# A change to a kernel

A Trainium2 kernel in raw Bass. Each change is traced through the code before it is run; then its result is given, and at the end why.

## The inputs

The reference program's inputs, by name, type and shape:

~~~text
x: float32 [32, 56, 128]
ctx_1024: float32 [32, 1500, 128]
L0_attn_w_qkv: float32 [384, 128]
L0_attn_w_proj: float32 [128, 128]
L0_attn_b_proj: float32 [128]
L0_xattn_wq: float32 [128, 128]
L0_xattn_wk: float32 [128, 128]
L0_xattn_wv: float32 [128, 128]
L0_xattn_w_proj: float32 [128, 128]
L0_xattn_b_proj: float32 [128]
L0_ffn_bn_gamma: float32 [128]
L0_ffn_bn_beta: float32 [128]
L0_ffn_w_q: float32 [2048, 128]
L0_ffn_keys_p: float32 [8, 32, 2, 128]
L0_ffn_down: float32 [8192, 128]
L0_ffn_up: float32 [8192, 128]
~~~

## The kernel

This version passes the check below. Parts that the changes do not touch are left out, as marked.

~~~python
import concourse.bass as bass
from concourse import mybir
from contextlib import ExitStack
F32 = mybir.dt.float32
F16 = mybir.dt.float16
U16 = mybir.dt.uint16
ALU = mybir.AluOpType
ACT = mybir.ActivationFunctionType
AX = mybir.AxisListType
B, T, C = 32, 56, 128
CTX = 1500
HEADS, HD = 16, 8
NH, NK, TOPK = 8, 32, 8
TP = 64
PAIRS = B // 2
AHEAD = 3
LOOPED = PAIRS - 2 * AHEAD
TOK = B * T
VW = 2 * HD + 2
ROWS = 125
NT = CTX // ROWS
BANK = 512
TG = 4
NG = NT // TG
TURNED = NG - 1
SPREAD = 112
RING = 4
TILE = 128
DUOS = TOK // (2 * TILE)
EXPERTS = NK * NK
U, V = 128, 8
HK = NH * TOPK
NCAND = 20
SPANS = ((0, 1, 8, 0), (1, 1, 4, 8), (2, 2, 2, 12), (4, 4, 1, 16))
LN_EPS = 1e-5
BN_EPS = 1e-5
W_UP = 16384.0
PACK_A = [("wq", C), ("wqs", C), ("wk", C), ("wks", C), ("ident", C), ("wv", C), ("cos", 2 * TP), ("sin", 2 * TP),
          ("slot", 4), ("bias1", C), ("wproj", C), ("xwq", C), ("xwk", C), ("xwv", C), ("xproj", C),
          ("bias2", C), ("gamma", 1), ("beta", 1)]
ROW_GROUPS = ((0, 2), (2, 8), (8, PAIRS))
PACK_B = [("keys", 2 * NH * NK), ("down", EXPERTS), ("up", EXPERTS)]
def columns(pack):
    at, out = 0, {}
    for name, n in pack:
        out[name] = (at, at + n)
        at += n
    return out, at
class Chain:
    def __init__(self, eng, sem):
        self.eng, self.sem, self.base, self.n = eng, sem, 0, 0
    def did(self, ins):
        ins.then_inc(self.sem, 1)
        self.n += 1
        return ins
    def wait(self, but=0):
        self.eng.wait_ge(self.sem, self.base + self.n - but)
    def wait_apart(self, stand, but=0):
        self.wait(but)
        self.eng.sem_inc(stand, 1)
    def enter(self, i, per_pass):
        self.start, self.per_pass = self.n, per_pass
        self.base = i * per_pass
    def leave(self, passes):
        assert self.n - self.start == self.per_pass, (self.n - self.start, self.per_pass)
        self.n, self.base = self.start + self.per_pass * passes, 0
def decoder_block(nc, x, zeros, ctx, ctx_t, pack_a, pack_b, pack_q, out):
# ... lines 68 to 70 left out
    with ExitStack() as stack:
        def sb(name, shape, dt=F32):
            return stack.enter_context(nc.sbuf_tensor(name, shape, dt))
        def sem(name):
            return stack.enter_context(nc.semaphore(name))
        KA = sb("KA", [128, na])
        KB = sb("KB", [128, nb])
        def wa(name):
            return KA[:, ca[name][0]:ca[name][1]]
        def wb(name):
            return KB[:, cb[name][0]:cb[name][1]]
        ident = wa("ident")
        XA = sb("XA", [128, 4 * PAIRS * C])
        def xpart(n):
            return XA[:, n * PAIRS * C:(n + 1) * PAIRS * C].rearrange("p (a c) -> p a c", c=C)
# ... lines 86 to 91 left out
        x2 = sb("x2", [128, PAIRS, C])
# ... lines 93 to 100 left out
        Wsim = sb("Wsim", [128, 2 * NH * NK])
        CTXF = 2 * NT * C
        ARENA = RING * CTXF + 2 * CTXF + 2 * CTX + NT * 128 + 1536
        AR = sb("AR", [128, ARENA])
        used = [0]
        def take(n):
            at = used[0]
            used[0] += n
            assert used[0] <= ARENA, (used[0], ARENA)
            return AR[:, at:at + n]
# ... lines 111 to 142 left out
        spare = sb("spare", [128, 2])
        xbn = sb("xbn", [128, 2, TILE])
        x2s = sb("x2s", [128, 2, TILE])
        val = sb("val", [128, 2, 2, NH, TOPK])
# ... lines 147 to 158 left out
        ev = sb("ev", [128, TILE], U16)
        w_hi = sb("w_hi", [128, TILE], F16)
        w_lo = sb("w_lo", [128, TILE], F16)
        pick_v = sb("pick_v", [128, V, TILE], F16)
        b_hi = sb("b_hi", [128, 2 * V, TILE], F16)
        b_lo = sb("b_lo", [128, 2 * V, TILE], F16)
        act_w = x2[:, :, :].rearrange("p a c -> p (a c)").rearrange("p (t v n) -> p t v n", t=2, v=V)
        iota_v = sb("iota_v", [128, V, TILE], U16)
        iota_u = sb("iota_u", [128, V], U16)
        iota_c = sb("iota_c", [128, NCAND, HK], U16)
        res = sb("res", [128, 2, C])
        PS = stack.enter_context(nc.psum_tensor("PS", [128, 8, BANK], F32))
        X_BANK = 5
        Q_BANKS = (0, 0, 0, 7)
        T_BANKS = ((3, 4), (5, 6), (3, 4))
        T_BANKS_0 = ((1, 2),) * 3
        P_BANKS = (5, 6, 3)
        TURNS = ((1, 0, 0), (1, 1, 1), (1, 2, 2), (0, 0, 4), (0, 1, 5), (0, 2, 6), (1, 3, 3), (0, 3, 0))
        def turned(p, g):
            return g + 1 if isinstance(p, int) and p == 0 else TURNED * p + (NG - TURNED + g + 1)
        def bank(n, a=0, b=BANK):
            return PS[:, n, a:b]
        s = {n: sem(n) for n in (
            "pads_in x_in0 x_in1 x_in2 ka_in ka2_in kb_in out_done ctx0 ctx1 ctx2 ctx3 "
            "dve pool apart apart_pool zeros_done folded fold_copied "
            "ln1_var ln1_std xc_ready xcT_psum xcT_ready qk_psum rope_ready rot_q_ready s1_half kx_ready bias_added "
            "s1_psum s1_read v_psum vx_ready p1_ready p1T_psum p1T_ready o1_psum att_ready attT_psum attT_ready "
            "y1_psum x1_done "
            "ln_var ln_std ln_done t_psum t_copied q2_psum q2_copied q2_ready "
            "cT_psum0 cT_psum1 cT_a cT_d cT_in0 cT_in1 s2_psum m2_ready p2_ready p2T_psum p2T_a p2T_d o2_psum o2_ready o2T_psum oT_ready y2_psum x2_done "
            "bn_var bn_std bn_ready h_psum h_done iota_done "
            "xbn_ready sim_psum sim_read best_ready weight_ready index_ready hit_ready cand_ready expert_ready "
            "x2s_ready ew_psum ew_copied ew_read eu8_ready first_u picks mix_psum bank_spread mix_copied mixed out_psum res_ready").split()}
        block = stack.enter_context(nc.Block())
        @block.sync
        def _(sp):
            sp.sem_inc(s["out_done"], 16)
            rows_out = out.rearrange("b t c -> (b t) c")
            for b in range(2):
                sp.dma_start(x0[b * TP + T:(b + 1) * TP, :, :], zeros).then_inc(s["pads_in"], 16)
            rows_in = x.rearrange("(a b) t c -> b t a c", b=2)
            def load_rows(n):
                half = slice(*ROW_GROUPS[n])
                for b in range(2):
                    sp.dma_start(x0[b * TP:b * TP + T, half, :], rows_in[b, :, half, :]).then_inc(s[f"x_in{n}"], 16)
            load_rows(0)
            load_rows(1)
            load_rows(2)
            sp.dma_start(KA[:, first_a:na], pack_a[:, first_a:na]).then_inc(s["ka2_in"], 16)
            sp.dma_start(KB[:, :], pack_b).then_inc(s["kb_in"], 16)
            def load(p, slot):
                src = ctx[bass.ds(2 * p, 2), :, :].rearrange("b (p t) c -> p b t c", t=NT)
                for a, z in ((0, SPREAD), (SPREAD, ROWS)):
                    sp.dma_start(ring[slot][a:z], src[a:z]).then_inc(s[f"ctx{slot}"], 16)
            for p in range(RING):
                load(p, p)
            sp.wait_ge(s["bias_added"], PAIRS)
            sp.dma_start(fwq, pack_q).then_inc(s["kb_in"], 16)
            def load_turned(p, par):
                sp.dma_start(ctxT[par][:, :, NG - 1, :], ctx_t[bass.ds(p, 1), :, :].rearrange("o c (b m) -> c (o b) m", b=2)).then_inc(s[f"cT_in{par}"], 16)
            sp.wait_ge(s["x1_done"], PAIRS)
            load_turned(1, 1)
            with sp.Fori(0, PAIRS // RING - 1) as i:
                for j in range(RING):
                    sp.wait_ge(s["s2_psum"], i * RING + (j + 1))
                    load_turned(i * RING + (j + 2), j % 2)
                    sp.wait_ge(s["o2_psum"], i * RING + (j + 1))
                    load((i + 1) * RING + j, j)
            for p in range(PAIRS - RING + 2, PAIRS):
                sp.wait_ge(s["s2_psum"], p - 1)
                load_turned(p, p % 2)
            with sp.Fori(0, DUOS) as i:
                sp.wait_ge(s["res_ready"], i + 2)
                sp.dma_start(rows_out[bass.ds(i * 2 * TILE, 2 * TILE), :].rearrange("(t p) c -> p t c", p=TILE),
                             res[:, :, :]).then_inc(s["out_done"], 16)
            sp.wait_ge(s["out_done"], 16 * DUOS + 16)
        @block.gpsimd
        def _(pool):
            ch = Chain(pool, s["pool"])
            for n in range(2):
# ... lines 239 to 247 left out
            pool.sem_inc(s["zeros_done"], 1)
            pool.wait_ge(s["ka_in"], 16)
            for name in ("pads_in", "x_in0", "x_in1", "x_in2"):
                pool.wait_ge(s[name], 32)
            def rotate(p, par):
                pool.wait_ge(s["rope_ready"], p + 1)
                pool.sem_inc(s["apart_pool"], 1)
                nc.gpsimd.tensor_tensor(rot_q[par], rope[:, 0:128], rope[:, 256:384], ALU.add).then_inc(s["rot_q_ready"], 1)
                nc.gpsimd.tensor_tensor(x1[:, bass.ds(p, 1), :], x0[:, bass.ds(p, 1), :],
                                        wa("bias1").rearrange("p (o c) -> p o c", o=1), ALU.add).then_inc(s["bias_added"], 1)
# ... lines 258 to 269 left out
            pool.sem_inc(s["iota_done"], 1)
            pool.wait_ge(s["q2_copied"], 1)
            for p in range(2):
                nc.gpsimd.tensor_copy(q2[p], q2T[:, p * 128:(p + 1) * 128]).then_inc(s["q2_ready"], 1)
            pool.wait_ge(s["q2_copied"], 4)
            with pool.Fori(0, PAIRS // 2 - 1) as i:
                for j in range(2):
                    pool.wait_ge(s["s2_psum"], 2 * i + (j + 1))
                    pool.sem_inc(s["apart_pool"], 1)
                    nc.gpsimd.tensor_copy(q2[j], q2T[:, bass.ds((2 * i + 2 + j) * 128, 128)]).then_inc(s["q2_ready"], 1)
            def numbers(i, t):
                pool.wait_ge(s["index_ready"], 2 * i + (t + 1))
                pool.sem_inc(s["apart_pool"], 1)
                ch.did(nc.gpsimd.tensor_scalar(idf[:, t, 0], idx[:, t, 0], float(NK), 0.0, ALU.mult, ALU.add))
                ch.did(nc.gpsimd.tensor_copy(idf[:, t, 1], idx[:, t, 1]))
                ch.wait()
                for a0, na_, nb_, at in SPANS:
                    ch.did(nc.gpsimd.tensor_tensor(
                        cexp[:, at:at + na_ * nb_, t, :].rearrange("p (a b) h -> p a b h", b=nb_),
                        idf[:, t, 0, :, a0:a0 + na_].rearrange("p h (a o) -> p a o h", o=1).to_broadcast([128, na_, nb_, NH]),
                        idf[:, t, 1, :, 0:nb_].rearrange("p h (o b) -> p o b h", o=1).to_broadcast([128, na_, nb_, NH]), ALU.add))
            def experts(i, t):
                if t == 0:
                    pool.wait_ge(s["cand_ready"], 2 * i + 2)
                ch.wait()
                pool.wait_ge(s["hit_ready"], 2 * i + (t + 1))
                h4 = hit[:, :, t, :].rearrange("p c (h k) -> p c h k", h=NH)
                nc.gpsimd.tensor_tensor(h4, h4, cexp[:, :, t, :].rearrange("p c (h o) -> p c h o", o=1).to_broadcast([128, NCAND, NH, TOPK]),
                                        ALU.mult).then_inc(s["expert_ready"], 1)
            def mix(i, gated):
                pool.wait_ge(s["mix_copied"], i + 1)
                pool.wait_ge(s["h_done"], (V // 2) * (i + 1))
                if gated:
                    pool.wait_ge(s["cand_ready"], 2 * i + 5)
                pool.sem_inc(s["apart_pool"], 1)
                for t in range(2):
                    nc.gpsimd.tensor_tensor(act_w[:, t], act_w[:, t], gelu[:, :, bass.ds(i * 2 * TILE + t * TILE, TILE)], ALU.mult).then_inc(s["mixed"], 1)
            def round_ahead(i):
                for t in range(2):
                    numbers(i, t)
                    experts(i, t)
            round_ahead(0)
            round_ahead(1)
            def duo(i, ahead=True):
                mix(i - 1, ahead)
                if ahead:
                    round_ahead(i + 1)
# ... lines 317 to 323 left out
        def within(p):
            return not isinstance(p, int) or 0 <= p < PAIRS
        def after(p, n):
            return not isinstance(p, int) or p >= n
        def before(i, n):
            return not isinstance(i, int) or i + n < DUOS
        def at(p, n):
            return isinstance(p, int) and p == n
        def self_attention(eng, step, chain=None, per_pass=0):
            for p in range(-AHEAD, AHEAD):
                step(p, p % 2)
            with eng.Fori(0, LOOPED // 2) as i:
                if chain:
                    chain.enter(i, per_pass)
                for j in range(2):
                    step(2 * i + (AHEAD + j), (AHEAD + j) % 2)
            if chain:
                chain.leave(LOOPED // 2)
            for p in range(AHEAD + LOOPED, PAIRS + 2):
                step(p, p % 2)
        @block.scalar
        def _(act):
            act.dma_start(KA[:, 0:first_a], pack_a[:, 0:first_a]).then_inc(s["ka_in"], 16)
            def ctx_copies(p, par, groups=range(TURNED), banks=T_BANKS):
                for g in groups:
                    act.wait_ge(s["cT_psum1"], turned(p, g))
                    nc.scalar.activation(ctxT[par][:, 1, g, :], bank(banks[g][1], 0, TG * ROWS), ACT.Copy).then_inc(s["cT_a"], 1)
            def table_ahead(n, function):
                nc.scalar.activation(spare[:, n:n + 1], ident[:, 0:1], function)
            def first_deviations(n):
                half = slice(*ROW_GROUPS[n])
                act.wait_ge(s["ln1_var"], n + 1)
                nc.scalar.activation(rstd[:, half], veps[:, half], ACT.Sqrt).then_inc(s["ln1_std"], 1)
            first_deviations(0)
            act.sem_inc(s["res_ready"], 1)
            act.wait_ge(s["zeros_done"], 1)
            def softmax(p, par):
                act.wait_ge(s["s1_read"], p + 1)
                nc.scalar.activation(prob1[par][:, :, 0:T], prob1[par][:, :, 0:T], ACT.Exp, scale=HD ** -0.5).then_inc(s["p1_ready"], 1)
            def att_copy(p):
                act.wait_ge(s["attT_psum"], p + 1)
                nc.scalar.activation(attT, bank(7, 0, 128), ACT.Copy).then_inc(s["attT_ready"], 1)
            def values(p, par):
                act.wait_ge(s["v_psum"], p + 1)
                if after(p, 2):
                    act.wait_ge(s["o1_psum"], p - 1)
                for a in range(2):
                    r = slice(a * TP, (a + 1) * TP)
                    nc.scalar.activation(vx[par][r, :, :, a * HD:(a + 1) * HD], bank(5, 0, 128)[r].rearrange("p (b h d) -> p b h d", b=2, d=HD),
                                         ACT.Copy).then_inc(s["vx_ready"], 1)
            def row_copy(p, par):
                act.wait_ge(s["xcT_psum"], p + 1)
                nc.scalar.activation(xcT[par], bank(6, 256, 384), ACT.Copy).then_inc(s["xcT_ready"], 1)
            def prob_copy(p):
                for g in range(2):
                    act.wait_ge(s["p1T_psum"], 2 * p + (g + 1))
                    nc.scalar.activation(prob1T[:, 4 * g:4 * g + 4, :], bank(3 + g).rearrange("p (h n) -> p h n", h=4), ACT.Copy).then_inc(s["p1T_ready"], 1)
            def step(p, par):
                if within(p - 1):
                    softmax(p - 1, 1 - par)
                if at(p, PAIRS - 1):
                    deviations(0, PAIRS - 4, 1)
                    act.wait_ge(s["folded"], 2)
                    for n, dst in enumerate((A2, Wvp)):
                        nc.scalar.activation(dst[:, :], bank(0, n * 128, n * 128 + 128), ACT.Copy).then_inc(s["fold_copied"], 1)
                if at(p, PAIRS):
                    ctx_copies(0, 0, (0,), T_BANKS_0)
# ... lines 391 to 409 left out
            def deviations(p0, p1, n):
                act.wait_ge(s["ln_var"], n)
                nc.scalar.activation(rstd[:, p0:p1], veps[:, p0:p1], ACT.Sqrt).then_inc(s["ln_std"], 1)
            def rows_copy(g):
                act.wait_ge(s["t_psum"], g + 1)
                nc.scalar.activation(xl2T[:, g * BANK:(g + 1) * BANK], bank(X_BANK), ACT.Copy).then_inc(s["t_copied"], 1)
            def queries_copy(g):
                act.wait_ge(s["q2_psum"], g + 1)
                nc.scalar.activation(q2T[:, g * BANK:(g + 1) * BANK], bank(Q_BANKS[g]), ACT.Copy).then_inc(s["q2_copied"], 1)
            self_attention(act, step)
            def prob_copies(p):
                for g in (0, 2):
                    act.wait_ge(s["p2T_psum"], NG * p + (g + 1))
                    nc.scalar.activation(prob2T[0:ROWS, g * TG:(g + 1) * TG, :],
                                         bank(P_BANKS[g])[0:ROWS, :].rearrange("p (t n) -> p t n", t=TG),
                                         ACT.Copy).then_inc(s["p2T_a"], 1)
            def exps(p, par):
                act.wait_ge(s["m2_ready"], p + 1)
                nc.scalar.activation(prob2[par].rearrange("p (g m) -> p g m", g=NG), PS[:, 0:NG, 0:TG * ROWS], ACT.Exp,
                                     bias=nb2[:, 0:1], scale=0.25, accum_out=sum2[:, par:par + 1]).then_inc(s["p2_ready"], 1)
            def out_copy(p):
                act.wait_ge(s["o2T_psum"], p + 1)
                nc.scalar.activation(oT, bank(7, 128, 256), ACT.Copy).then_inc(s["oT_ready"], 1)
# ... lines 433 to 445 left out
            def step(p, par):
                out_copy(p - 1)
                ctx_copies(p + 1, 1 - par)
                prob_copies(p)
                exps(p + 1, 1 - par)
# ... lines 451 to 458 left out
            prob_copies(15)
            def token_copies(n0, n1):
                for n in range(n0, n1):
                    normal, g, b = TURNS[n]
                    act.wait_ge(s["t_psum"], 4 + n + 1)
                    nc.scalar.activation((xlT if normal else x2T)[:, g * 448:(g + 1) * 448].rearrange("p (a t) -> p a t", t=T),
                                         bank(b).rearrange("p (a t) -> p a t", t=TP)[:, :, 0:T], ACT.Copy).then_inc(s["t_copied"], 1)
            token_copies(0, 2)
            out_copy(15)
            token_copies(2, 6)
            deviations(PAIRS - 4, PAIRS, 4)
            token_copies(6, 7)
            act.wait_ge(s["bn_var"], 1)
            nc.scalar.activation(bsc[:, 1:2], bsc[:, 0:1], ACT.Sqrt).then_inc(s["bn_std"], 1)
            act.wait_ge(s["folded"], 3)
            nc.scalar.activation(Wsim[:, :], bank(7), ACT.Copy).then_inc(s["fold_copied"], 1)
            token_copies(7, 8)
            act.wait_ge(s["bn_ready"], 1)
            def normed(i, t):
                act.wait_ge(s["sim_psum"], 2 * i + (t + 1))
                nc.scalar.activation(xbn[:, t, :], xlT[:, bass.ds(i * 2 * TILE + t * TILE, TILE)], ACT.Identity,
                                     scale=bsc[:, 2:3], bias=bsc[:, 3:4]).then_inc(s["xbn_ready"], 1)
            def weights(i, t):
                act.wait_ge(s["best_ready"], 2 * i + (t + 1))
                if after(i, 1) and t == 0:
                    act.wait_ge(s["ew_psum"], i)
                nc.scalar.activation(weight[:, t, :].rearrange("p (h k) -> p h k", h=NH), best[:, t], ACT.Sigmoid).then_inc(s["weight_ready"], 1)
            def mix_copies(i):
                act.wait_ge(s["mix_psum"], i + 2)
                for b in range(4):
                    last = nc.scalar.activation(act_w[:, :, :, b * 32:(b + 1) * 32].rearrange("p t v n -> p (t v) n"),
                                                bank(b).rearrange("p (n w) -> p w n", w=2 * V), ACT.Copy, scale=1.0 / W_UP)
                last.then_inc(s["mix_copied"], 1)
            def rows(i):
                act.wait_ge(s["out_psum"], i + 1)
                act.wait_ge(s["out_done"], 16 * i + 16)
                nc.scalar.activation(res[:, :, :], bank(7, 0, 256).rearrange("p (t c) -> p t c", t=2), ACT.Copy).then_inc(s["res_ready"], 1)
            def residual(i):
                for t in range(2):
                    last = nc.scalar.activation(x2s[:, t, :], x2T[:, bass.ds(i * 2 * TILE + t * TILE, TILE)], ACT.Copy)
                last.then_inc(s["x2s_ready"], 1)
            def gelus(i):
                for r in range(V // 2):
                    act.wait_ge(s["h_psum"], (V // 2) * i + (r + 1))
                    nc.scalar.activation(gelu[:, 2 * r:2 * r + 2, bass.ds(i * 2 * TILE, 2 * TILE)],
                                         bank(6 + r % 2).rearrange("p (v n) -> p v n", v=2), ACT.Gelu).then_inc(s["h_done"], 1)
            def expert_copies(i):
                act.wait_ge(s["ew_psum"], i + 1)
                nc.scalar.activation(eT[:, :], bank(6, 0, 128), ACT.Copy)
                nc.scalar.activation(w_hi[:, :], bank(6, 128, 256), ACT.Copy, scale=W_UP).then_inc(s["ew_copied"], 1)
            def first_u(i):
                act.wait_ge(s["eu8_ready"], i + 1)
                nc.scalar.activation(pick_u[:, :, 0:V], eu8[:, :, :], ACT.Relu, scale=-1.0, bias=1.0).then_inc(s["first_u"], 1)
            def duo(i):
                if after(i, 1):
                    mix_copies(i - 1)
                if before(i, 2):
                    normed(i + 2, 0)
                expert_copies(i)
                if before(i, 1):
                    weights(i + 1, 0)
                if after(i, 1):
                    rows(i - 1)
                    residual(i)
                first_u(i)
                gelus(i)
                if before(i, 2):
                    normed(i + 2, 1)
                if before(i, 1):
                    weights(i + 1, 1)
            for n in range(2):
                for t in range(2):
                    normed(n, t)
            residual(0)
            for t in range(2):
                weights(0, t)
            duo(0)
            with act.Fori(0, (DUOS - 3) // 2) as i:
                for j in range(2):
                    duo(2 * i + (1 + j))
            duo(DUOS - 2)
            duo(DUOS - 1)
            rows(DUOS - 1)
        @block.vector
        def _(dve):
            ch = Chain(dve, s["dve"])
            def aggregates(p0, p1):
                ch.wait()
                for p in range(p0, p1):
                    ch.did(nc.vector.bn_aggr(mv[:, p, :], stats[:, p, :]))
            def variances(done, p0=0, p1=PAIRS):
                ch.wait()
                nc.vector.tensor_scalar_add(veps[:, p0:p1], mv[:, p0:p1, 1], LN_EPS).then_inc(s[done], 1)
            def pair_stats(src, p):
                ch.did(nc.vector.bn_stats(stats[:, bass.ds(p, 1), :].rearrange("p o c -> p (o c)"), src[:, bass.ds(p, 1), :].rearrange("p o c -> p (o c)")))
            def inverse(p0, p1):
                ch.did(nc.vector.reciprocal(rstd[:, p0:p1], rstd[:, p0:p1]))
                ch.wait()
            def layer_norm(src, p0, p1):
                for p in range(p0, p1):
                    last = nc.vector.tensor_scalar(xn_[:, p, :], src[:, p, :], mv[:, p, 0:1], rstd[:, p:p + 1], ALU.subtract, ALU.mult)
                    if p % 4 == 3 or p == p1 - 1:
                        last.then_inc(s["ln_done"], 1)
                    else:
                        last.then_inc(s["dve"], 1)
                        ch.n += 1
            def ctx_copies(p, par, groups=range(TURNED), banks=T_BANKS):
                for g in groups:
                    dve.wait_ge(s["cT_psum0"], turned(p, g))
                    nc.vector.tensor_copy(ctxT[par][:, 0, g, :], bank(banks[g][0], 0, TG * ROWS)).then_inc(s["cT_d"], 1)
            dve.wait_ge(s["pads_in"], 32)
            def first_norm(n):
                a, z = ROW_GROUPS[n]
                dve.wait_ge(s[f"x_in{n}"], 32)
                for p in range(a, z):
                    ch.did(nc.vector.bn_stats(stats[:, p, :], x0[:, p, :]))
                aggregates(a, z)
                variances("ln1_var", a, z)
            def first_inverse(n):
                dve.wait_ge(s["ln1_std"], n + 1)
                inverse(*ROW_GROUPS[n])
            first_norm(0)
            first_inverse(0)
            dve.wait_ge(s["ka_in"], 16)
            def normed(p, par):
                nc.vector.tensor_scalar(xc[par], x0[:, bass.ds(p, 1), :].rearrange("p o c -> p (o c)"), mv[:, bass.ds(p, 1), 0],
                                        rstd[:, bass.ds(p, 1)], ALU.subtract, ALU.mult).then_inc(s["xc_ready"], 1)
            def rotate(p, par):
                dve.wait_ge(s["qk_psum"], p + 1)
                if after(p, 1):
                    dve.wait_ge(s["rot_q_ready"], p)
                nc.vector.tensor_tensor(rope.rearrange("p (t r n) -> p t r n", t=2, r=2), bank(0).rearrange("p (t r n) -> p t r n", t=2, r=2),
                                        KA[:, ca["cos"][0]:ca["sin"][1]].rearrange("p (t o n) -> p t o n", t=2, o=1).to_broadcast([128, 2, 2, 128]),
                                        ALU.mult).then_inc(s["rope_ready"], 1)
                dve.wait_ge(s["rope_ready"], p + 1)
                if after(p, 1):
                    dve.wait_ge(s["kx_ready"], p)
                ch.did(nc.vector.tensor_tensor(rot_k, rope[:, 128:256], rope[:, 384:512], ALU.add))
# ... lines 597 to 599 left out
            def softmax(p, par):
                dve.wait_ge(s["s1_psum"], p + 1)
                S = PS[:, 1:3, :].rearrange("p b (h k) -> p (b h) k", k=TP)[:, :, 0:T]
                ch.did(nc.vector.tensor_reduce(neg1[:, :], S, AX.X, ALU.max, negate=True))
                ch.wait()
                nc.vector.tensor_tensor(prob1[par][:, :, 0:T], S, neg1[:, :].rearrange("p (h o) -> p h o", o=1).to_broadcast([128, HEADS, T]),
                                        ALU.add).then_inc(s["s1_read"], 1)
            def normalise1(p):
                dve.wait_ge(s["o1_psum"], p + 1)
                o = bank(6, 0, HEADS // 2 * VW).rearrange("p (h d) -> p h d", d=VW)
                ch.did(nc.vector.reciprocal(inv1[:, :].rearrange("p (h a) -> p h a", a=2), o[:, :, 2 * HD:VW]))
                ch.wait()
                nc.vector.tensor_tensor(att.rearrange("p (h a d) -> p h a d", a=2, d=HD), o[:, :, 0:2 * HD].rearrange("p h (a d) -> p h a d", a=2),
                                        inv1[:, :].rearrange("p (h a o) -> p h a o", a=2, o=1).to_broadcast([128, HEADS // 2, 2, HD]),
                                        ALU.mult).then_inc(s["att_ready"], 1)
            def residual1(p):
                dve.wait_ge(s["y1_psum"], p + 1)
                dve.wait_ge(s["bias_added"], p + 1)
                nc.vector.tensor_tensor(x1[:, bass.ds(p, 1), :], bank(7, 128, 256).rearrange("p (o n) -> p o n", o=1),
                                        x1[:, bass.ds(p, 1), :], ALU.add).then_inc(s["x1_done"], 1)
                dve.wait_ge(s["x1_done"], p + 1)
                pair_stats(x1, p)
# ... lines 622 to 654 left out
            def maximum(p):
                dve.wait_ge(s["s2_psum"], p + 1)
                ch.did(nc.vector.tensor_reduce(max2[:, :], PS[:, 0:NG, 0:TG * ROWS], AX.XY, ALU.max))
                ch.wait()
                nc.vector.tensor_scalar_mul(nb2[:, :], max2[:, :], -0.25).then_inc(s["m2_ready"], 1)
            def prob_copy(p, par):
                dve.wait_ge(s["p2_ready"], p + 1)
                nc.vector.reciprocal(inv2[:, par:par + 1], sum2[:, par:par + 1]).then_inc(s["dve"], 1)
                ch.n += 1
                dve.wait_ge(s["p2T_psum"], NG * p + 2)
                nc.vector.tensor_copy(prob2T[0:ROWS, TG:2 * TG, :],
                                      bank(P_BANKS[1])[0:ROWS, :].rearrange("p (t n) -> p t n", t=TG)).then_inc(s["p2T_d"], 1)
            def residual(p, par):
                dve.wait_ge(s["y2_psum"], p + 1)
                nc.vector.tensor_tensor(x2[:, bass.ds(p, 1), :], bank(7, 256, 384).rearrange("p (o n) -> p o n", o=1),
                                        x1[:, bass.ds(p, 1), :], ALU.add).then_inc(s["x2_done"], 1)
                dve.wait_ge(s["x2_done"], p + 2)
                pair_stats(x2, p)
            def normalise(p, par):
                dve.wait_ge(s["o2_psum"], p + 1)
                nc.vector.tensor_scalar(o2, bank(7, 0, 128), inv2[:, par:par + 1], None, ALU.mult).then_inc(s["o2_ready"], 1)
# ... lines 676 to 688 left out
            def step(p, par):
                normalise(p - 1, 1 - par)
                ctx_copies(p + 1, 1 - par)
                residual(p - 1, 1 - par)
                prob_copy(p, par)
                maximum(p + 1)
# ... lines 695 to 708 left out
            prob_copy(15, 1)
            layer_norm(x2, 8, PAIRS - 4)
            normalise(15, 1)
            def token_stats(g):
                dve.wait_ge(s["t_copied"], 4 + TURNS.index((1, g, g)) + 1)
                ch.did(nc.vector.bn_stats(bst[:, g, :], xlT[:, g * 448:(g + 1) * 448]))
            for g in range(2):
# ... lines 716 to 721 left out
            inverse(PAIRS - 4, PAIRS)
            layer_norm(x2, PAIRS - 4, PAIRS)
            token_stats(3)
            ch.wait()
            ch.did(nc.vector.bn_aggr(bmv[:, :], bst[:, :, :].rearrange("p a b -> p (a b)")))
            ch.wait()
            nc.vector.tensor_scalar_add(bsc[:, 0:1], bmv[:, 1:2], BN_EPS).then_inc(s["bn_var"], 1)
            dve.wait_ge(s["bn_std"], 1)
            ch.did(nc.vector.reciprocal(bsc[:, 0:1], bsc[:, 1:2]))
            ch.wait()
            ch.did(nc.vector.tensor_tensor(bsc[:, 2:3], bsc[:, 0:1], wa("gamma"), ALU.mult))
            ch.wait()
            ch.did(nc.vector.tensor_tensor(bsc[:, 0:1], bmv[:, 0:1], bsc[:, 2:3], ALU.mult))
            ch.wait()
            nc.vector.tensor_tensor(bsc[:, 3:4], wa("beta"), bsc[:, 0:1], ALU.subtract).then_inc(s["bn_ready"], 1)
            dve.sem_inc(s["sim_read"], 2)
            def best_keys(i, t):
                dve.wait_ge(s["sim_psum"], 2 * i + (2 + t + 1))
                if after(i, 1):
                    dve.wait_ge(s["expert_ready"], 2 * i + (t - 1))
                    dve.wait_ge(s["weight_ready"], 2 * i + (t - 1))
                dve.sem_inc(s["apart"], 1)
                v_t, i_t = val[:, t], idx[:, t]
                sim = bank(4 + t).rearrange("p (a h k) -> p a h k", a=2, h=NH)
                def places(a, h0, h1):
                    for h in range(h0, h1):
                        ch.did(nc.vector.max_index(i_t[:, a, h, :], v_t[:, a, h, :], sim[:, a, h, :]))
                for a in range(2):
                    for h in range(NH):
                        ch.did(nc.vector.max(v_t[:, a, h, :], sim[:, a, h, :]))
                ch.wait_apart(s["apart"], but=NH)
                places(0, 0, 2)
                ch.wait(but=2)
                for a0, na_, nb_, at in SPANS:
                    last = nc.vector.tensor_tensor(
                        cand[:, t, :, at:at + na_ * nb_].rearrange("p h (a b) -> p h a b", b=nb_),
                        v_t[:, 0, :, a0:a0 + na_].rearrange("p h (a o) -> p h a o", o=1).to_broadcast([128, NH, na_, nb_]),
                        v_t[:, 1, :, 0:nb_].rearrange("p h (o b) -> p h o b", o=1).to_broadcast([128, NH, na_, nb_]), ALU.add)
                    if at + na_ * nb_ < NCAND:
                        ch.did(last)
                last.then_inc(s["cand_ready"], 1)
                places(0, 2, NH)
                places(1, 0, NH)
                ch.wait(but=2 * NH - 2)
                dve.wait_ge(s["cand_ready"], 2 * i + (t + 1))
                dve.sem_inc(s["apart"], 1)
                for h in range(NH):
                    ch.did(nc.vector.max(best[:, t, h, :], cand[:, t, h, :]))
                ch.wait(but=NH)
                dve.sem_inc(s["sim_read"], 1)
                dve.sem_inc(s["index_ready"], 1)
                for half in range(2):
                    ch.wait_apart(s["apart"], but=NH // 2)
                    if half:
                        dve.sem_inc(s["best_ready"], 1)
                    for h in range(half * NH // 2, (half + 1) * NH // 2):
                        ch.did(nc.vector.max_index(pos[:, t, h, :], best[:, t, h, :], cand[:, t, h, :]))
            def mark(i, t, but=0):
                ch.wait(but)
                if after(i, 1):
                    dve.wait_ge(s["ew_psum"], i)
                nc.vector.tensor_tensor(
                    hit[:, :, t, :], pos[:, t].rearrange("p (o h) k -> p o (h k)", o=1).to_broadcast([128, NCAND, HK]),
                    iota_c[:, :, :], ALU.is_equal).then_inc(s["hit_ready"], 1)
            def parts(i):
                dve.wait_ge(s["ew_copied"], i + 1)
                ch.did(nc.vector.scalar_tensor_tensor(w_lo[:, :], bank(6, 128, 256), W_UP, w_hi[:, :], ALU.mult, ALU.subtract))
                ch.did(nc.vector.tensor_single_scalar(ev[:, :], eT[:, :], V - 1, op=ALU.bitwise_and))
                ch.did(nc.vector.tensor_single_scalar(eu[:, :], eT[:, :], V.bit_length() - 1, op=ALU.logical_shift_right))
# ... lines 791 to 814 left out
            def duo(i):
                best_keys(i + 1, 0)
                parts(i)
                mark(i + 1, 0, but=3)
                picks(i)
                best_keys(i + 1, 1)
                mark(i + 1, 1)
# ... lines 822 to 826 left out
            for b in range(4):
                dve.wait_ge(s["bank_spread"], b + 1)
                for t in range(2):
                    n0 = (DUOS - 1) * 2 * TILE + t * TILE + b * 32
                    last = nc.vector.scalar_tensor_tensor(
                        act_w[:, t, :, b * 32:(b + 1) * 32], bank(b).rearrange("p (n t v) -> p t v n", t=2, v=V)[:, t], 1.0 / W_UP,
                        gelu[:, :, n0:n0 + 32], ALU.mult, ALU.mult)
                    last.then_inc(s["mixed" if b == 3 else "dve"], 1)
                    ch.n += b < 3
                if b == 2:
                    ch.wait()
        @block.tensor
        def _(pe):
            mm = nc.tensor.matmul
            one = dict(start=True, stop=True)
            pe.wait_ge(s["ka_in"], 16)
            def projections(p, par):
                pe.wait_ge(s["xcT_ready"], p + 1)
                if after(p, 1):
                    pe.wait_ge(s["rope_ready"], p)
                for n, w in enumerate(("wq", "wk", "wqs", "wks")):
                    last = mm(bank(0, n * 128, n * 128 + 128), wa(w), xcT[par], **one)
                last.then_inc(s["qk_psum"], 1)
            def turn1(p):
                pe.wait_ge(s["att_ready"], p + 1)
                if after(p, 1):
                    pe.wait_ge(s["x1_done"], p)
                nc.tensor.transpose(bank(7, 0, 128), att, ident).then_inc(s["attT_psum"], 1)
            def values(p, par):
                if after(p, 1):
                    pe.wait_ge(s["vx_ready"], 2 * p)
                for b in range(2):
                    for a in range(2):
                        last = mm(bank(5, b * 64, b * 64 + 64)[a * TP:(a + 1) * TP, :], xcT[par][:, b * TP:(b + 1) * TP],
                                  wa("wv")[:, a * 64:a * 64 + 64], **one)
                last.then_inc(s["v_psum"], 1)
            def turn_rows(p, par):
                pe.wait_ge(s["xc_ready"], p + 1)
                if after(p, 5):
                    pe.wait_ge(s["att_ready"], p - 3)
                nc.tensor.transpose(bank(6, 256, 384), xc[par], ident).then_inc(s["xcT_psum"], 1)
            def scores1(p, par, half):
                if half == 0:
                    pe.wait_ge(s["rot_q_ready"], p + 1)
                    pe.wait_ge(s["kx_ready"], p + 1)
                    if after(p, 1):
                        pe.wait_ge(s["s1_read"], p)
                else:
# ... lines 875 to 884 left out
            def project1(p):
                pe.wait_ge(s["attT_ready"], p + 1)
                mm(bank(7, 128, 256), attT, wa("wproj"), **one).then_inc(s["y1_psum"], 1)
            def prob_transposes(p, par):
                pe.wait_ge(s["p1_ready"], p + 1)
                for h in range(HEADS // 2):
                    last = nc.tensor.transpose(bank(3 + h // 4, (h % 4) * 128, (h % 4) * 128 + 128),
                                               prob1[par][:, 2 * h:2 * h + 2, :].rearrange("p h k -> p (h k)"), ident)
                    if h % 4 == 3:
                        last.then_inc(s["p1T_psum"], 1)
            def products1(p, par):
                pe.wait_ge(s["xcT_ready"], min(p + 4, PAIRS) if isinstance(p, int) else p + 4)
                pe.wait_ge(s["vx_ready"], 2 * p + 2)
                for h in range(HEADS // 2):
                    if h % 4 == 0:
                        pe.wait_ge(s["p1T_ready"], 2 * p + (1 + h // 4))
                    for b in range(2):
                        last = mm(bank(6, h * VW, (h + 1) * VW)[b * TP:(b + 1) * TP, :],
                                  prob1T[:, h, b * TP:(b + 1) * TP], vx[par][:, b, h, :], **one)
                last.then_inc(s["o1_psum"], 1)
            def arrived(slot, use):
                pe.wait_ge(s[f"ctx{slot}"], 32 * use)
            def fold_projections():
                pe.wait_ge(s["rope_ready"], PAIRS)
                mm(bank(0, 0, 128), wa("xwq"), wa("xwk"), **one).then_inc(s["folded"], 1)
                mm(bank(0, 128, 256), wa("xwv"), wa("xproj"), **one).then_inc(s["folded"], 1)
            def fold_keys(n0, n1):
                pe.wait_ge(s["kb_in"], 32)
                for n in range(n0, n1):
                    last = mm(bank(7, n * NK, (n + 1) * NK), fwq[:, n * C:(n + 1) * C], wb("keys")[:, n * NK:(n + 1) * NK], **one)
                if n1 == 2 * NH:
                    last.then_inc(s["folded"], 1)
            def ctx_transposes(p, slot, groups=range(TURNED), banks=T_BANKS):
                for g in groups:
                    for b in range(2):
                        if banks is T_BANKS_0:
                            if g:
                                pe.wait_ge(s["cT_d" if b == 0 else "cT_a"], g)
                        for k in range(TG):
                            last = nc.tensor.transpose(bank(banks[g][b], k * ROWS, (k + 1) * ROWS), ring[slot][0:ROWS, b, g * TG + k, :],
                                                       ident[0:ROWS, 0:ROWS])
                        last.then_inc(s[f"cT_psum{b}"], 1)
            def turn_four(g):
                pe.wait_ge(s["ln_done"], g + 1)
                if g == 0:
                    pe.wait_ge(s["vx_ready"], 2 * PAIRS)
                else:
                    pe.wait_ge(s["t_copied"], g)
                for a in range(4):
                    last = nc.tensor.transpose(bank(X_BANK, a * 128, a * 128 + 128), xn_[:, 4 * g + a, :], ident)
                last.then_inc(s["t_psum"], 1)
            def queries(g):
                pe.wait_ge(s["t_copied"], g + 1)
                if g == 0:
                    pe.wait_ge(s["fold_copied"], 2)
                elif g < 3:
                    pe.wait_ge(s["q2_copied"], g)
                else:
                    pe.wait_ge(s["x1_done"], PAIRS)
                mm(bank(Q_BANKS[g]), A2[:, :], xl2T[:, g * BANK:(g + 1) * BANK], **one).then_inc(s["q2_psum"], 1)
            def step(p, par):
                if at(p, 1):
# ... lines 947 to 979 left out
            def scores(p, par, use=0):
                pe.wait_ge(s["q2_ready"], p + 1)
                for g in range(NG):
                    if g < TURNED or at(p, 0):
                        pe.wait_ge(s["cT_d"], turned(p, g))
                        pe.wait_ge(s["cT_a"], turned(p, g))
                    else:
                        pe.wait_ge(s[f"cT_in{par}"], 16 * use)
                    for b in range(2):
                        last = mm(PS[b * TP:(b + 1) * TP, g, 0:TG * ROWS], q2[par][:, b * TP:(b + 1) * TP], ctxT[par][:, b, g, :], **one)
                last.then_inc(s["s2_psum"], 1)
            def products(p, par, slot):
# ... lines 992 to 998 left out
                for g in range(NG):
                    if g == 1:
                        pe.wait_ge(s["p2T_d"], p + 1)
                    else:
                        pe.wait_ge(s["p2T_a"], 2 * p + (1 if g == 0 else 2))
                    for t in range(g * TG, (g + 1) * TG):
                        for b in range(2):
# ... lines 1006 to 1008 left out
            def turn(p):
                pe.wait_ge(s["o2_ready"], p + 1)
                nc.tensor.transpose(bank(7, 128, 256), o2, ident).then_inc(s["o2T_psum"], 1)
            def project(p):
                pe.wait_ge(s["oT_ready"], p + 1)
                mm(bank(7, 256, 384), oT, Wvp[:, :], **one).then_inc(s["y2_psum"], 1)
            queries(1)
            ctx_transposes(0, 0, (2,), T_BANKS_0)
# ... lines 1017 to 1031 left out
            def step(p, par, slot, use, use_t):
                arrived((slot + 1) % RING, use)
                ctx_transposes(p + 1, (slot + 1) % RING, (0,))
                turn(p - 1)
                ctx_transposes(p + 1, (slot + 1) % RING, (1,))
                project(p - 1)
                scores(p + 1, 1 - par, use_t)
                pe.wait_ge(s["x2_done"], p + 1)
                products(p, par, slot)
# ... lines 1041 to 1049 left out
            def token_turns(n0, n1):
                for n in range(n0, n1):
                    normal, g, b = TURNS[n]
                    if normal:
                        pe.wait_ge(s["ln_done"], 4 + g + 1)
                    elif g == 3:
                        pe.wait_ge(s["x2_done"], PAIRS + 1)
                        pe.wait_ge(s["t_copied"], 4 + 1)
                    for a in range(4):
                        last = nc.tensor.transpose(bank(b, a * 128, a * 128 + 128), (xn_ if normal else x2)[:, 4 * g + a, :], ident)
                    last.then_inc(s["t_psum"], 1)
            token_turns(0, 2)
            turn(15)
            token_turns(2, 4)
            project(15)
            token_turns(4, 6)
            pe.wait_ge(s["x2_done"], PAIRS + 1)
            fold_keys(0, 8)
            token_turns(6, 7)
            fold_keys(8, 2 * NH)
            token_turns(7, 8)
            pe.wait_ge(s["fold_copied"], 3)
            pe.wait_ge(s["t_copied"], 12)
            pe.sem_inc(s["mix_psum"], 1)
            pe.sem_inc(s["sim_psum"], 2)
            def hidden(i):
                for r in range(V // 2):
                    if r == 0:
                        pe.wait_ge(s["ew_read"], i + 1)
                    elif r == 1:
                        pe.wait_ge(s["res_ready"], i + 1)
                    else:
                        pe.wait_ge(s["h_done"], (V // 2) * i + (r - 1))
                    for k in range(2):
                        v = 2 * r + k
                        last = mm(bank(6 + r % 2, k * 256, k * 256 + 256), wb("down")[:, v * U:(v + 1) * U],
                                  xlT[:, bass.ds(i * 2 * TILE, 2 * TILE)], **one)
                    last.then_inc(s["h_psum"], 1)
            def key_scores(i, t):
                pe.wait_ge(s["xbn_ready"], 2 * i + (t + 1))
                pe.wait_ge(s["sim_read"], 2 * i + (t + 1))
                mm(bank(4 + t), xbn[:, t, :], Wsim[:, :], **one).then_inc(s["sim_psum"], 1)
            def weight_transpose(i):
                pe.wait_ge(s["weight_ready"], 2 * i + 2)
                if after(i, 1):
                    pe.wait_ge(s["h_done"], (V // 2) * i - 1)
                nc.tensor.transpose(bank(6, 128, 256), weight[:, :, :].rearrange("p t k -> p (t k)"), ident)
            def expert_transposes(i):
                pe.wait_ge(s["expert_ready"], 2 * i + 2)
                for n in range(NCAND):
                    last = mm(bank(6, 0, 128), hit[:, n, :, :].rearrange("p t k -> p (t k)"), ident16[:, :], start=n == 0, stop=n == NCAND - 1)
                last.then_inc(s["ew_psum"], 1)
            def spread(i, by_bank=False):
                pe.wait_ge(s["picks"], i + 1)
                pe.wait_ge(s["first_u"], i + 1)
                if after(i, 1):
                    pe.wait_ge(s["mix_copied"], i)
                for n in range(TILE):
                    o = bank(n // 32, (n % 32) * 16, (n % 32) * 16 + 16)
                    mm(o, pick_u[:, n, :], b_hi[:, :, n], start=True, stop=False)
                    last = mm(o, pick_u[:, n, :], b_lo[:, :, n], start=False, stop=True)
                    if by_bank and n % 32 == 31:
                        last.then_inc(s["bank_spread"], 1)
                if not by_bank:
                    last.then_inc(s["mix_psum"], 1)
            def gather(i):
                pe.wait_ge(s["x2s_ready"], i + 1)
                pe.wait_ge(s["h_done"], (V // 2) * (i + 1))
                pe.wait_ge(s["res_ready"], i + 1)
                for t in range(2):
                    o = bank(7, t * 128, t * 128 + 128)
                    mm(o, x2s[:, t, :], ident, start=True, stop=False)
                    pe.wait_ge(s["mixed"], 2 * i + (t + 1))
                    for v in range(V):
                        last = mm(o, act_w[:, t, v, :], wb("up")[:, v * C:(v + 1) * C], start=False, stop=v == V - 1)
                last.then_inc(s["out_psum"], 1)
            def duo(i):
                weight_transpose(i)
                if before(i, 1):
                    key_scores(i + 1, 1)
                expert_transposes(i)
                if after(i, 1):
                    gather(i - 1)
                if before(i, 2):
                    key_scores(i + 2, 0)
                hidden(i)
                spread(i, by_bank=not before(i, 1))
# ... lines 1137 to 1161 left out
def kernel(**inputs):
# ... lines 1163 to 1190 left out
    args = [nc.dram_tensor(n, v.shape, mybir.dt.from_np(v.dtype), kind="ExternalInput").ap() for n, v in arrays.items()]
    out = nc.dram_tensor("out", (B, T, C), F32, kind="ExternalOutput").ap()
# ... lines 1193 to 1196 left out
~~~

## The check

Each version is built for the chip and then run in the instruction-level simulator with its race detector on. The run must end, and the outputs must be finite and agree with the reference within bounds. A version can fail by a data race, a semaphore race, a deadlock, NaN or inf, wrong values, a read of memory that it has not written, or a refusal by the build. The simulator fills memory that was never written with NaN and refuses most reads of bytes that still belong to an earlier tile.

## Change 1, to the kernel above

~~~diff
--- before.py
+++ after.py
@@ -187,7 +187,7 @@
             "ln_var ln_std ln_done t_psum t_copied q2_psum q2_copied q2_ready "
             "cT_psum0 cT_psum1 cT_a cT_d cT_in0 cT_in1 s2_psum m2_ready p2_ready p2T_psum p2T_a p2T_d o2_psum o2_ready o2T_psum oT_ready y2_psum x2_done "
             "bn_var bn_std bn_ready h_psum h_done iota_done "
-            "xbn_ready sim_psum sim_read best_ready weight_ready index_ready hit_ready cand_ready expert_ready "
+            "xbn_ready sim_half sim_psum sim_read best_ready weight_ready index_ready hit_ready cand_ready expert_ready "
             "x2s_ready ew_psum ew_copied ew_read eu8_ready first_u picks mix_psum bank_spread mix_copied mixed out_psum res_ready").split()}
         block = stack.enter_context(nc.Block())
         @block.sync
@@ -472,10 +472,10 @@
             nc.scalar.activation(bsc[:, 1:2], bsc[:, 0:1], ACT.Sqrt).then_inc(s["bn_std"], 1)
             act.wait_ge(s["folded"], 3)
             nc.scalar.activation(Wsim[:, :], bank(7), ACT.Copy).then_inc(s["fold_copied"], 1)
-            token_copies(7, 8)
             act.wait_ge(s["bn_ready"], 1)
             def normed(i, t):
-                act.wait_ge(s["sim_psum"], 2 * i + (t + 1))
+                if after(i, 1):
+                    act.wait_ge(s["sim_psum"], 2 * i + (t + 1))
                 nc.scalar.activation(xbn[:, t, :], xlT[:, bass.ds(i * 2 * TILE + t * TILE, TILE)], ACT.Identity,
                                      scale=bsc[:, 2:3], bias=bsc[:, 3:4]).then_inc(s["xbn_ready"], 1)
             def weights(i, t):
@@ -526,9 +526,11 @@
                     normed(i + 2, 1)
                 if before(i, 1):
                     weights(i + 1, 1)
-            for n in range(2):
-                for t in range(2):
-                    normed(n, t)
+            for t in range(2):
+                normed(0, t)
+            token_copies(7, 8)
+            for t in range(2):
+                normed(1, t)
             residual(0)
             for t in range(2):
                 weights(0, t)
@@ -736,7 +738,11 @@
             nc.vector.tensor_tensor(bsc[:, 3:4], wa("beta"), bsc[:, 0:1], ALU.subtract).then_inc(s["bn_ready"], 1)
             dve.sem_inc(s["sim_read"], 2)
             def best_keys(i, t):
-                dve.wait_ge(s["sim_psum"], 2 * i + (2 + t + 1))
+                in_halves = not after(i, 1) and t == 0
+                if in_halves:
+                    dve.wait_ge(s["sim_half"], 1)
+                else:
+                    dve.wait_ge(s["sim_psum"], 2 * i + (2 + t + 1))
                 if after(i, 1):
                     dve.wait_ge(s["expert_ready"], 2 * i + (t - 1))
                     dve.wait_ge(s["weight_ready"], 2 * i + (t - 1))
@@ -747,6 +753,8 @@
                     for h in range(h0, h1):
                         ch.did(nc.vector.max_index(i_t[:, a, h, :], v_t[:, a, h, :], sim[:, a, h, :]))
                 for a in range(2):
+                    if in_halves and a == 1:
+                        dve.wait_ge(s["sim_psum"], 2 * i + (2 + t + 1))
                     for h in range(NH):
                         ch.did(nc.vector.max(v_t[:, a, h, :], sim[:, a, h, :]))
                 ch.wait_apart(s["apart"], but=NH)
@@ -1069,7 +1077,7 @@
             fold_keys(8, 2 * NH)
             token_turns(7, 8)
             pe.wait_ge(s["fold_copied"], 3)
-            pe.wait_ge(s["t_copied"], 12)
+            pe.wait_ge(s["t_copied"], 11)
             pe.sem_inc(s["mix_psum"], 1)
             pe.sem_inc(s["sim_psum"], 2)
             def hidden(i):
@@ -1088,7 +1096,15 @@
             def key_scores(i, t):
                 pe.wait_ge(s["xbn_ready"], 2 * i + (t + 1))
                 pe.wait_ge(s["sim_read"], 2 * i + (t + 1))
-                mm(bank(4 + t), xbn[:, t, :], Wsim[:, :], **one).then_inc(s["sim_psum"], 1)
+                if at(i, 0) and t == 0:
+                    for a in range(2):
+                        part = slice(a * NH * NK, (a + 1) * NH * NK)
+                        last = mm(bank(4)[:, part], xbn[:, 0, :], Wsim[:, part], **one)
+                        if a == 0:
+                            last.then_inc(s["sim_half"], 1)
+                    last.then_inc(s["sim_psum"], 1)
+                else:
+                    mm(bank(4 + t), xbn[:, t, :], Wsim[:, :], **one).then_inc(s["sim_psum"], 1)
             def weight_transpose(i):
                 pe.wait_ge(s["weight_ready"], 2 * i + 2)
                 if after(i, 1):
@@ -1102,6 +1118,8 @@
             def spread(i, by_bank=False):
                 pe.wait_ge(s["picks"], i + 1)
                 pe.wait_ge(s["first_u"], i + 1)
+                if at(i, 0):
+                    pe.wait_ge(s["t_copied"], 12)
                 if after(i, 1):
                     pe.wait_ge(s["mix_copied"], i)
                 for n in range(TILE):
~~~

### Trace

1. The diff in order.
 - The semaphore list gains `sim_half`.
 - ACT: `token_copies(7, 8)` (bank 0 to `x2T` columns 1344 to 1791, `t_copied` 12) leaves its place before the `bn_ready` wait.
 - ACT `normed`: the `sim_psum` wait applies only for i >= 1; it writes `xbn`.
 - ACT prologue: `normed(0, 0)`, `normed(0, 1)`, the bank 0 copy, then `normed(1, t)`.
 - DVE `best_keys(0, 0)`: starts on `sim_half` >= 1, and waits on `sim_psum` >= 3 only before a == 1; it reads bank 4.
 - PE: the `t_copied` wait before the two `sem_inc` lines drops from 12 to 11.
 - PE `key_scores(0, 0)`: two matmuls of 256 columns into bank 4; the first raises `sim_half`, the second `sim_psum`.
 - PE `spread(0)`: gains a wait on `t_copied` >= 12.

2. Semaphore `sim_half`. It is created by the same `split()` as the others. One increment is made, in the branch `at(i, 0) and t == 0`, and one wait reads it at 1. `in_halves` is `not after(i, 1) and t == 0`, so it needs a literal i below 1. No second increment can meet the wait.

3. The weakened `t_copied` wait. Four `rows_copy` increments give 4, and token copies n = 0 to 6 bring it to 11. Those seven copies read banks `TURNS[n][2]`: 0, 1, 2, 4, 5, 6, 3. The only token bank still unread at 11 is bank 0 under n = 7. `key_scores` writes banks 4 and 5, whose copies are n = 3 and n = 4, counts 8 and 9. Bank 6 is count 10. Bank 7 was read by the `Wsim` copy, and `pe.wait_ge(s["fold_copied"], 3)` covers that.

4. Can `spread(0)` overwrite bank 0 before ACT has read it? Its first matmul has `o = bank(0, 0, 16)`. Before it stands `if at(i, 0): pe.wait_ge(s["t_copied"], 12)`. The PE peel lines are partly left out, but `duo` with a loop variable would call `gather(i - 1)`, so the first duo has to be a literal 0. The printed wait then closes bank 0. `hidden(0)` writes only 6 and 7, and the transposes for experts and weights write bank 6.

5. Does the new ACT order deadlock? ACT waits on `bn_ready`, which DVE gives after `token_stats(3)`; that waits on 4 + `TURNS.index((1, 3, 3))` + 1 = 4 + 6 + 1 = 11. ACT has already issued copies 0 to 6, so 11 is reached. `normed(0, 0)` and `normed(0, 1)` then raise `xbn_ready` to 1 and 2 with no wait. `token_copies(7, 8)` waits on `t_psum` >= 12, raised by `token_turns(7, 8)`, which PE runs before it stops at 11. That turn waits on `x2_done` and `t_copied` >= 5, both earlier. `normed(1, 0)` waits on `sim_psum` >= 3: PE's 2 plus `key_scores(0, 0)`, whose needs are `xbn_ready` >= 1 and `sim_read` >= 1, the latter from `dve.sem_inc(s["sim_read"], 2)`. `normed(1, 1)` needs 4, from `key_scores(0, 1)`. No cycle appears.

6. The removed wait in `normed(0, t)`. Does ACT read `xlT` before its own copies have landed? `xlT` is written at n = 0, 1, 2, 6. `bn_ready` follows a DVE wait on `t_copied` >= 11, and `t_copied` is raised by those copies at completion. The `bn_ready` wait on ACT therefore orders all of `xlT`, and also `bsc[:, 2:4]`: column 2 through `ch.wait()`, column 3 through the increment. `xbn` has no earlier reader in the printed code. This suspicion ends at `bn_ready`.

7. `x2T` group 3 is now written later. `residual(0)` reads columns 0 to 255, from copy n = 3, ordered by count 11 as in step 6. Columns 1344 and up are read first by `residual(5)` (columns 1280 to 1535). Before that ACT passes `mix_copies`, which waits on `mix_psum` from a `spread` that stands behind `spread(0)`, whose own wait was `t_copied` >= 12. That read is ordered.

8. `act_w` is a view of `x2`, and token turn 7 reads `x2`. The first printed write is `mix_copies(0)` behind `mix_psum` >= 2, after PE's `spread(0)`, which waits for the copy of that turn's result.

9. Operands of the split matmul. `part` is 0:256, then 256:512, each 1 KiB in one bank; `Wsim` has 512 columns. The view `sim` puts a = 0 in columns 0 to 255. The second `start=True` clears the written bits of all of bank 4, but per the Trainium skill's PSUM page only bits are cleared, not data, and the first half is already a finished group. Values stay right.

10. Bank 4 in time. PE issues
 - mm A: bank 4, columns 0 to 255, then `sim_half` = 1;
 - mm B: bank 4, columns 256 to 511, then `sim_psum` = 3.
 There is no wait between A and B. DVE passes `dve.wait_ge(s["sim_half"], 1)` and runs `nc.vector.max(v_t[:, 0, h, :], sim[:, 0, h, :])` for h = 0 to 7, all reads of bank 4 on 128 partitions. The `sim_psum` >= 3 wait comes only at a == 1, after the eight reads have been issued.

11. Does anything order mm B against those eight reads? PE waits on no DVE semaphore between A and B: `sim_read` was taken before A, at value 2 from the initial increment. DVE's other waits are under `after(i, 1)`, false for i = 0. `sem_inc(s["apart"], 1)` raises a count and does not hold DVE for B. So no happens-before edge exists in either direction. The columns are disjoint, yet the PSUM page of the Trainium skill says that a TensorE write and a VectorE read in one bank and quadrant at once collide even at disjoint columns, with wrong data for the reader. All four quadrants are shared.

12. Does the timing hide it? DVE's last printed work before `best_keys(0, 0)` is the batch norm scalars, and PE needs `xbn_ready`, which comes after them. DVE is very likely already standing at `sim_half` when A completes, while B is just behind A streaming 256 columns. The overlap is the purpose of the change. Elsewhere the kernel holds such pairs apart: `products1` waits on `xcT_ready` up to p + 4 before writing bank 6 columns that `row_copy` does not read.

13. Later trips. `key_scores(0, 1)` writes bank 5 only. `key_scores(1, 0)` waits on `sim_read` >= 3, which DVE raises after `best_keys(0, 0)` has finished its `max_index` reads. `best_keys(1, 0)` and those up to the last duo use the full `sim_psum` wait, so the conflict is confined to the first tile.

14. Weighing. The moved bank 0 copy, the count 11 and the dropped `normed` wait all close. The one fault is mm B writing bank 4 while the first eight DVE maxima read it, with no order on any schedule. The forecast is a reported PSUM bank conflict, ahead of any comparison of values; the exposure would remain only if the detector judged by bytes alone.

Verdict before the run: it fails with a data race (chance of passing: 8 in 100).

### Result

The version failed with a data race.

~~~text
PsumBankConflict: PSUM bank conflict (core 0): DVE READ(PS) and the earlier PE WRITE(PS) both use PSUM bank 4, partitions 0-31, and nothing orders them: the earlier instruction is PE instruction #1728 and engine DVE is only synchronized with PE instructions through #1727.
Prior Instruction I-4509 :  PE Matmult out=[dt.float32@PS_set+2304:[[4096, 128], [1, 256]]] in=[dt.float32@Wsim_set+256:[[512, 128], [1, 256]], dt.float32@xbn_set:[[256, 128], [1, 128]]] start_tensor_calc=True stop_tensor_calc=True tile_size=(128, 128) tile_position=(0, 0)  update:S[sim_psum]++1
Current Instruction I-1964 : DVE Max out=[dt.float32@val_set:[[256, 128], [1, 8]]] in=[dt.float32@PS_set+2048:[[4096, 128], [1, 32]]]  update:S[dve]++1
~~~

## Trying a fix

Steps 10 and 11 found this. PE #1728 (I-4509) writes columns 256 to 511 of bank 4; DVE's Max (I-1964) reads from column 0 after `sim_half`, which covers only #1727. The second half needs another bank; bank 3 is free from `t_copied` 11 until `spread(0)`.

~~~diff
--- before.py
+++ after.py
@@ -749,13 +749,13 @@
                 dve.sem_inc(s["apart"], 1)
                 v_t, i_t = val[:, t], idx[:, t]
-                sim = bank(4 + t).rearrange("p (a h k) -> p a h k", a=2, h=NH)
+                sim = [bank(4 + t - (a if in_halves else 0)).rearrange("p (a h k) -> p a h k", a=2, h=NH) for a in range(2)]
                 def places(a, h0, h1):
                     for h in range(h0, h1):
-                        ch.did(nc.vector.max_index(i_t[:, a, h, :], v_t[:, a, h, :], sim[:, a, h, :]))
+                        ch.did(nc.vector.max_index(i_t[:, a, h, :], v_t[:, a, h, :], sim[a][:, a, h, :]))
                 for a in range(2):
                     if in_halves and a == 1:
                         dve.wait_ge(s["sim_psum"], 2 * i + (2 + t + 1))
                     for h in range(NH):
-                        ch.did(nc.vector.max(v_t[:, a, h, :], sim[:, a, h, :]))
+                        ch.did(nc.vector.max(v_t[:, a, h, :], sim[a][:, a, h, :]))
                 ch.wait_apart(s["apart"], but=NH)
                 places(0, 0, 2)
@@ -1100,5 +1100,5 @@
                     for a in range(2):
                         part = slice(a * NH * NK, (a + 1) * NH * NK)
-                        last = mm(bank(4)[:, part], xbn[:, 0, :], Wsim[:, part], **one)
+                        last = mm(bank(4 - a)[:, part], xbn[:, 0, :], Wsim[:, part], **one)
                         if a == 0:
                             last.then_inc(s["sim_half"], 1)
~~~

The early maxima now read bank 4 while the second matmul writes bank 3, and bank 3 is read only after `sim_psum` reaches 3. Token copy 6, count 11, empties bank 3 beforehand. `spread(0)` writes it only after `picks`, behind the DVE wait that covers the last `max_index`. Counts are unchanged. The remaining risk lies in left-out prologue lines that might use bank 3 or hide a second fault; it looks small. Chance of passing: 88 in 100.

The patched version passed the check.

The pass confirms that bank 4 for the first half and bank 3 for the second leave no reported conflict and give right values; the patched version was not run on a chip. The patch cures the fault and gives up no overlap or part of the change, only bank 3 for this tile. Bank 1 or 2 would likely serve too. That `spread(0)` writes bank 3 after the last read does not need the left-out line that raises `picks`: `weight_transpose(0)` stands before it in PE's `duo` and waits on `weight_ready` >= 2, which ACT gives after `best_ready` >= 2, and DVE raises `best_ready` only behind waits that cover the `max_index` reads. The calls of the first tile on PE and DVE are in left-out lines, so that nothing else there uses bank 3 rests on the run.

## Why change 1 failed

The deciding rule is in the message and on the PSUM page of the Trainium skill: two engines must be kept apart by bank and quadrant, not by address. Before the change, one full-width matmul and one `sim_psum` wait put every bank 4 read of `best_keys(0, 0)` behind the whole write.

A chip is exposed too (not run): by that page, overlapping accesses raise `PSUM_COLLISION` even at disjoint columns and mostly give the reader wrong data.

The trace in hindsight. The forecast was right. Steps 10 and 11 decided it and hold; step 9 supplied the column layout. The message settles step 14's doubt about a detector that judged "by bytes alone": it judges by bank.

Step 4 inferred the literal first duo on PE from left-out lines, and step 12's timing was an estimate. The failing run stopped at the conflict, before it reached what steps 4, 7 and 8 close. The patched version keeps the moved bank 0 copy, the count of 11 and the dropped `normed` wait, and it passed with them, though no run tested any of them alone. No second fault showed.

To carry over. When a matmul is split so that a reader can start on the first part, check whether the parts share a PSUM bank and quadrant. If they do, and the reader is another engine, a wait must order its read and each later write there, however disjoint the columns: the reader waits for the write, or the write waits for the read. Otherwise the later part must go to a bank or quadrant that is free at that time.
